# A change to a kernel

A Trainium2 kernel in Tile for eight cores. Each change is traced through the code before it is run; then its result is given, and at the end why.

## The inputs

From the reference program:

~~~python
kernel_name = 'mk_conv_preact_d1_conv_nchw32_7370de'
_drawn_inputs = setup_float32
def setup_float32(seed: int = 0):
    np.random.seed(seed)
    _w = jnp.asarray
    def _rec_inputs():
        import jax
        import jax.numpy as jnp
        _gk = jax.random.key(0)
        x = 1.508e-05 + 1 * jax.random.normal(jax.random.fold_in(_gk, 1), (8, 32, 512, 512), jnp.float32)
        return x
    x = _rec_inputs()
    def _L0_conv_setup():
        import jax, jax.numpy as jnp
        import numpy as np
        LEVELS = 3
        def _wavelet_pyramid(x, levels=LEVELS):
            B, C, H, W = x.shape
            k1 = jnp.array([0.25, 0.5, 0.25], dtype=x.dtype)
            K = jnp.outer(k1, k1)[None, None]
            result = x
            for level in range(levels):
                sh, sw = (H // 2 ** level, W // 2 ** level)
                if min(sh, sw) <= 2:
                    break
                temp = result[:, :, :sh, :sw].reshape(B * C, 1, sh, sw)
                approx = jax.lax.conv_general_dilated(temp, K, window_strides=(1, 1), padding='SAME', dimension_numbers=('NCHW', 'OIHW', 'NCHW'))
                down = approx[:, :, ::2, ::2][:, :, :sh // 2, :sw // 2]
                result = result.at[:, :, :sh // 2, :sw // 2].set(down.reshape(B, C, sh // 2, sw // 2))
            return result
        key = jax.random.key(0)
        x = jax.random.normal(key, (8, 32, 512, 512), dtype=jnp.float32)
        return {'x': x}
    _L0_conv_all = _L0_conv_setup()
    _L0_conv_in = {k: v for k, v in _L0_conv_all.items() if k in ()}
    del _L0_conv_all
    return {
        "x": x,
    }
def setup_float32(seed=0):
    import zlib
    import numpy as np
    out = dict(_drawn_inputs(seed))
    spreads = {}
    factors = {}
    for name, (base, spread) in spreads.items():
        noise = np.random.default_rng([zlib.crc32(name.encode()), seed]).standard_normal(out[name].shape)
        drawn = base * np.exp(spread * noise) if base else spread * noise
        out[name] = jnp.asarray(drawn.astype(out[name].dtype))
    for name, factor in factors.items():
        out[name] = (out[name] * factor).astype(out[name].dtype)
    return out
def setup_inputs():
    return {k: jnp.asarray(v).astype(jnp.bfloat16) for k, v in setup_float32(0).items()}
~~~

## The kernel

This version passes the check below.

~~~python
import numpy as np
from concourse import mybir
import concourse.bass as bass
from concourse.replica_groups import get_cc_xor_peer_info
GROUPS = [list(range(8))]
K = 2
XB = 3
PF = 2
N0 = 3
T = 20
HEAD = 3
COUNT = {1: 20, 4: 20, 5: 20, 2: 17, 3: 16, 6: 16, 7: 16}
ORDER = [1, 4, 5, 2, 3, 6, 7]
EPS = 1e-5
BF, F32 = mybir.dt.bfloat16, mybir.dt.float32
ALU = mybir.AluOpType
ACT = mybir.ActivationFunctionType
def plan():
    g = 0
    steps = []
    for t in range(T):
        row = {}
        if t < N0:
            row[0] = g
            g += 1
        for j in ORDER:
            n, tt, m = COUNT[j] - HEAD, t - HEAD, T - HEAD
            if t < HEAD or ((tt + 1) * n) // m > (tt * n) // m:
                row[j] = g
                g += 1
        steps.append(row)
    assert g == 128, g
    return steps
def input_shard_spec():
    return {}
def low(mask, n):
    out = 0
    while n:
        b = mask & -mask
        out |= b
        mask ^= b
        n -= 1
    return out
def weight_table():
    def sel(off, limit, w):
        m = np.zeros((128, 128), np.float32)
        for c in (0, 64):
            for p in range(limit):
                src = 2 * p + off
                if src >= 0:
                    m[c + src, c + p] = w
        return m
    def keep(limit):
        m = np.zeros((128, 128), np.float32)
        for c in (0, 64):
            for p in range(limit, 64):
                m[c + p, c + p] = 1.0
        return m
    mats, at = [], {}
    def add(key, m):
        at[key] = len(mats)
        mats.append(m)
    add(("keep", 0), keep(32))
    for off in (-1, 0, 1):
        for d in (0, 1):
            if not (off == -1 and d == 0):
                add((0, off, d, 0), sel(off, 32, 0.125 if d == 0 else 0.0625))
    for lev, lim in ((1, 16), (2, 8)):
        add(("keep", lev), keep(lim))
        by = {}
        for off in (-1, 0, 1):
            for d in (0, 1):
                for e in (0, 1):
                    if off == -1 and d == 0:
                        continue
                    w = (0.5 if d == 0 else 0.25) * (0.5 if e == 0 else 0.25)
                    if (off, w) not in by:
                        by[off, w] = len(mats)
                        mats.append(sel(off, lim, w))
                    at[lev, off, d, e] = by[off, w]
    return np.concatenate(mats, axis=1), at
def taps(rows):
    lo, n = rows.start, len(rows)
    off = 0 if lo < 4 else 1
    out = [(lo, n, (2 * lo) % 8, off, 0), (lo, n, (2 * lo + 1) % 8, off, 1)]
    if lo % 4 == 0:
        out.append((lo, 1, 7, off - 1, 1))
        lo, n = lo + 1, n - 1
    if n:
        out.append((lo, n, (2 * lo - 1) % 8, off, 1))
    return out
def kernel(tc, ins, outs):
    nc = tc.nc
    x, out = ins["x"], outs[0]
    xg = x[:].flatten().rearrange("(g p f) -> g p f", g=128, p=128)
    og = out[:].flatten().rearrange("(g p f) -> g p f", g=128, p=128)
    steps = plan()
    P, SP = mybir.EngineType.Pool, mybir.EngineType.SP
    wnp, at = weight_table()
    NW = wnp.shape[1] // 128
    wdram = nc.inline_tensor(wnp.astype(mybir.dt.np(BF)) if hasattr(mybir.dt, "np") else wnp.astype(__import__("ml_dtypes").bfloat16), name="wtab")
    rowc = np.ones((128, 1), np.float32)
    rowc[0] = rowc[64] = 0.75
    cdram = nc.inline_tensor(rowc, name="rowc")
    with tc.tile_pool(name="fix", bufs=1) as fix, tc.tile_pool(name="wk", bufs=2) as wk, \
            tc.tile_pool(name="ps", bufs=1, space=bass.MemoryType.PSUM) as ps, \
            tc.tile_pool(name="ps2", bufs=2, space=bass.MemoryType.PSUM) as ps2:
        xb = [fix.tile([128, 4096], BF, name=f"xb{i}") for i in range(XB)]
        slots = {(j, k): fix.tile([128, 4096], BF, name=f"slot{j}_{k}") for j in ORDER for k in range(K)}
        W = fix.tile([128, NW * 128], BF, name="W")
        rowt = fix.tile([128, 1], F32, name="rowt")
        onesA = fix.tile([128, 128], F32, name="onesA")
        onesB = fix.tile([128, 128], F32, name="onesB")
        dn0s = [fix.tile([128, 8, 258], BF, name=f"dn0_{i}") for i in range(2)]
        dn1s = [fix.tile([128, 8, 130], BF, name=f"dn1_{i}") for i in range(2)]
        nc.vector.memset(onesA[:], 1.0 / 256)
        epst = fix.tile([128, 1], F32, name="epst")
        nc.vector.memset(epst[:], EPS)
        nc.vector.memset(onesB[:], 1.0 / (256 * 2048))
        for d in dn0s + dn1s:
            nc.vector.memset(d[:, :, 0:2], 0.0)
        def wt(key):
            i = at[key]
            return W[:, i * 128:(i + 1) * 128]
        def loads(rank, t):
            if t < T and rank in steps[t]:
                nc.sync.dma_start(out=xb[t % XB][:], in_=xg[steps[t][rank]])
        for arm in tc.SwitchCoreId([SP], n=128):
            for t in range(PF):
                loads(arm.logical % 8, t)
        nc.scalar.dma_start(out=rowt[:], in_=cdram[:])
        nc.scalar.dma_start(out=W[:], in_=wdram[:])
        def compute(t):
            xf = xb[t % XB]
            x3 = xf[:].rearrange("p (s w) -> p s w", s=8)
            dn0, dn1 = dn0s[t % 2], dn1s[t % 2]
            st = wk.tile([128, 4], F32, name="st")
            junk = wk.tile([128, 2048], BF, name="junk", bufs=1)
            nc.scalar.activation(junk[:], xf[:, 0:2048], ACT.Identity, accum_out=st[:, 2:3])
            nc.scalar.activation(junk[:], xf[:, 0:2048], ACT.Square, accum_out=st[:, 3:4])
            bs = wk.tile([128, 4, 6], F32, name="bs")
            for c in range(4):
                nc.vector.bn_stats(bs[:, c, :], xf[:, 2048 + c * 512:2560 + c * 512])
            nc.vector.bn_aggr(st[:, 0:2], bs[:].rearrange("p a b -> p (a b)"))
            nc.vector.scalar_tensor_tensor(st[:, 1:2], st[:, 0:1], st[:, 0:1], st[:, 1:2], ALU.mult, ALU.add)
            sp = ps.tile([128, 2], F32, name="sp")
            nc.tensor.matmul(sp[:], onesA[:], st[:, 0:2], start=True, stop=False)
            nc.tensor.matmul(sp[:], onesB[:], st[:, 2:4], start=False, stop=True)
            h = wk.tile([128, 8, 256], BF, name="h")
            tt = wk.tile([128, 8, 256], BF, name="tt", bufs=1)
            u0 = wk.tile([128, 8, 1], F32, name="u0")
            nc.vector.tensor_tensor(tt[:, :, 1:256], x3[:, :, 1:510:2], x3[:, :, 3:512:2], ALU.add)
            nc.vector.scalar_tensor_tensor(h[:, :, 1:256], x3[:, :, 2:512:2], 2.0, tt[:, :, 1:256], ALU.mult, ALU.add)
            nc.vector.scalar_tensor_tensor(u0[:], x3[:, :, 0:1], 2.0, x3[:, :, 1:2], ALU.mult, ALU.add)
            mv = wk.tile([128, 2], F32, name="mv")
            q = wk.tile([128, 6], F32, name="q")
            nc.vector.tensor_copy(mv[:], sp[:])
            M = mv[:, 0:1]
            nc.vector.tensor_scalar(h[:, :, 0:1], u0[:], M, None, ALU.add)
            nc.vector.scalar_tensor_tensor(q[:, 0:1], M, M, mv[:, 1:2], ALU.mult, ALU.subtract)
            nc.vector.tensor_scalar(q[:, 1:2], q[:, 0:1], -1.0, 0.0, ALU.mult, ALU.max)
            R, B, A, B0 = q[:, 2:3], q[:, 3:4], q[:, 4:5], q[:, 5:6]
            nc.scalar.activation(q[:, 0:1], q[:, 1:2], ACT.Sqrt, bias=epst[:])
            nc.vector.reciprocal(R, q[:, 0:1])
            nc.vector.tensor_scalar(B, M, R, -1.0, ALU.mult, ALU.mult)
            nc.vector.tensor_scalar(A, R, 1.0, None, ALU.add)
            nc.vector.tensor_scalar(B0, B, rowt[:], None, ALU.mult)
            y = wk.tile([128, 8, 512], BF, name="y")
            nc.vector.tensor_scalar(y[:, :, 256:512], x3[:, :, 256:512], A, B, ALU.mult, ALU.add)
            for half in range(2):
                p0 = ps2.tile([128, 4, 256], F32, name="p0")
                for r in (4 * half, 4 * half + 2):
                    o = r - 4 * half
                    nc.tensor.matmul(p0[:, o:o + 2, :], wt(("keep", 0)), x3[:, r:r + 2, 0:256], start=True, stop=False)
                    tp = taps(range(r, r + 2))
                    for i, (lo, n, pl, off, d) in enumerate(tp):
                        lo -= 4 * half
                        nc.tensor.matmul(p0[:, lo:lo + n, :], wt((0, off, d, 0)), h[:, pl:pl + 2 * n - 1:2, :],
                                         start=False, stop=i == len(tp) - 1)
                if half == 0:
                    nc.scalar.activation(dn0[:, 0:1, 2:258], p0[:, 0:1, :], ACT.Identity, bias=B0, scale=R)
                    nc.scalar.activation(dn0[:, 1:4, 2:258], p0[:, 1:4, :], ACT.Identity, bias=B, scale=R)
                else:
                    nc.scalar.activation(dn0[:, 4:8, 2:258], p0[:], ACT.Identity, bias=B, scale=R)
            nc.vector.tensor_tensor(y[:, :, 128:256], x3[:, :, 128:256], dn0[:, :, 130:258], ALU.add)
            def level(lev, src, dst, n, per):
                for r in range(0, 8, per):
                    o = dst[:, r:r + per, :]
                    nc.tensor.matmul(o, wt(("keep", lev)), src[:, r:r + per, 2:2 + n], start=True, stop=False)
                    jobs = [(e, job) for a in range(r, r + per, min(per, 4)) for job in taps(range(a, a + min(per, 4)))
                            for e in (-1, 0, 1)]
                    for i, (e, (lo, m, pl, off, d)) in enumerate(jobs):
                        nc.tensor.matmul(dst[:, lo:lo + m, :], wt((lev, off, d, abs(e))),
                                         src[:, pl:pl + 2 * m - 1:2, 2 + e:2 + e + 2 * n - 1:2],
                                         start=False, stop=i == len(jobs) - 1)
            p1 = ps.tile([128, 8, 128], F32, name="p1")
            level(1, dn0, p1, 128, 4)
            nc.scalar.copy(dn1[:, :, 2:130], p1[:])
            nc.vector.tensor_tensor(y[:, :, 64:128], x3[:, :, 64:128], dn1[:, :, 66:130], ALU.add)
            p2 = ps.tile([128, 8, 64], F32, name="p2")
            level(2, dn1, p2, 64, 8)
            nc.vector.tensor_tensor(y[:, :, 0:64], x3[:, :, 0:64], p2[:], ALU.add)
            return y
        sem_slots = [s[:] for s in slots.values()]
        with tc.collective(replica_groups=GROUPS, shared_outs=sem_slots, sems=8 * K) as cc:
            arr = {(j, k): cc.sems[i * K + k] for i, j in enumerate(ORDER) for k in range(K)}
            cred = [cc.sems[7 * K + k] for k in range(K)]
            sent = {j: 0 for j in range(8)}
            nsend = {j: sum(j in r for r in steps) for j in range(8)}
            for t, row in enumerate(steps):
                y = compute(t)
                yf = y[:].rearrange("p s w -> p (s w)")
                for arm in tc.SwitchCoreId([P, SP], n=128):
                    rank = arm.logical % 8
                    loads(rank, t + PF)
                    if rank == 0:
                        if t == 0:
                            cc.wait_entry_barrier(synchronizes=sem_slots)
                        if 0 in row:
                            nc.sync.dma_start(out=og[row[0]], in_=yf)
                        for j in ORDER:
                            if j in row:
                                k = sent[j] % K
                                sl = slots[(j, k)]
                                p = get_cc_xor_peer_info(arm.logical, j)
                                pj = get_cc_xor_peer_info(arm.logical ^ j, j)
                                cc.wait_inc(arr[(j, k)], bin(pj.peer_dma_mask).count("1"), acquire=[sl[:]])
                                nc.sync.dma_start(out=og[row[j]], in_=sl[:])
                                if sent[j] + K < nsend[j]:
                                    cc.remote_sem_update(cred[k], pid=p.peer_pid, routing_id=p.peer_routing_id,
                                                         dma_engine_mask=low(p.peer_dma_mask, 1), release=[sl[:]])
                    elif rank in row:
                        k = sent[rank] % K
                        p = get_cc_xor_peer_info(arm.logical, rank)
                        if sent[rank] >= K:
                            cc.wait_inc(cred[k], 1, block_collective=True)
                        cc.remote_dma(slots[(rank, k)][:], yf, remote_sem=arr[(rank, k)], pid=p.peer_pid,
                                      routing_id=p.peer_routing_id, dma_engine_mask=p.peer_dma_mask)
                for j in row:
                    sent[j] += 1
~~~

## The check

Each version is built for the chip and then run in the instruction-level simulator with its race detector on. The run must end, and the outputs must be finite and agree with the reference within bounds. A version can fail by a data race, a semaphore race, a deadlock, NaN or inf, wrong values, a read of memory that it has not written, or a refusal by the build. The simulator fills memory that was never written with NaN and refuses most reads of bytes that still belong to an earlier tile. Tile gives a tile its slot at its first write; tiles of one tag take their slots in the order in which the code first writes them, while other ready work may be reordered; a deadlock over slots is found when the kernel is built. The race detector takes semaphore waits and drains, with what follows from them, as order. Queue order serves between TensorE's matmuls and transposes, except in the row-tile case below; on another engine it does not order a compute instruction's write after an earlier compute instruction's read, whatever the distance. It also counts as data races, when nothing orders them, two engines on one PSUM bank and 32-partition quadrant, reads included; two matmuls from different row tiles of one tiling mode into one bank and quadrant; and two Pool instructions in which different Q7 cores both read or both write the same 16 partitions, the cores being counted from each operand's start partition. A wait on an engine's compute instruction covers its earlier compute instructions. Most reads of SBUF or PSUM bytes last written under another tensor's name are refused, padding included.

## Change 1, to the kernel above

~~~diff
--- before.py
+++ after.py
@@ -1,3 +1,4 @@
+import ml_dtypes
 import numpy as np
 from concourse import mybir
 import concourse.bass as bass
@@ -7,14 +8,15 @@
 XB = 3
 PF = 2
 N0 = 3
-T = 20
+COUNT = {1: 19, 4: 19, 5: 19, 2: 17, 3: 17, 6: 17, 7: 17}
+T = max(COUNT.values())
 HEAD = 3
-COUNT = {1: 20, 4: 20, 5: 20, 2: 17, 3: 16, 6: 16, 7: 16}
-ORDER = [1, 4, 5, 2, 3, 6, 7]
+ORDER = [1, 4, 2, 5, 3, 6, 7]
 EPS = 1e-5
 BF, F32 = mybir.dt.bfloat16, mybir.dt.float32
 ALU = mybir.AluOpType
 ACT = mybir.ActivationFunctionType
+ET = mybir.EngineType
 def plan():
     g = 0
     steps = []
@@ -42,33 +44,30 @@
         n -= 1
     return out
 def weight_table():
-    def sel(off, limit, w):
+    mats, at = [], {}
+    def sel(off, limit, w, base=0):
         m = np.zeros((128, 128), np.float32)
         for c in (0, 64):
             for p in range(limit):
-                src = 2 * p + off
-                if src >= 0:
+                src = 2 * p + off - base
+                if 0 <= src < 64:
                     m[c + src, c + p] = w
         return m
-    def keep(limit):
+    for half in (0, 1):
+        for off in (0, 1, -1):
+            for d in (0, 1):
+                if not (off == -1 and d == 0):
+                    at[0, half, off, d] = len(mats)
+                    mats.append(sel(off, 64, 0.125 if d == 0 else 0.0625, 64 * half))
+    for lev, lim in ((1, 32), (2, 16)):
         m = np.zeros((128, 128), np.float32)
         for c in (0, 64):
-            for p in range(limit, 64):
+            for p in range(lim, 64):
                 m[c + p, c + p] = 1.0
-        return m
-    mats, at = [], {}
-    def add(key, m):
-        at[key] = len(mats)
+        at["keep", lev] = len(mats)
         mats.append(m)
-    add(("keep", 0), keep(32))
-    for off in (-1, 0, 1):
-        for d in (0, 1):
-            if not (off == -1 and d == 0):
-                add((0, off, d, 0), sel(off, 32, 0.125 if d == 0 else 0.0625))
-    for lev, lim in ((1, 16), (2, 8)):
-        add(("keep", lev), keep(lim))
         by = {}
-        for off in (-1, 0, 1):
+        for off in (0, 1, -1):
             for d in (0, 1):
                 for e in (0, 1):
                     if off == -1 and d == 0:
@@ -79,44 +78,44 @@
                         mats.append(sel(off, lim, w))
                     at[lev, off, d, e] = by[off, w]
     return np.concatenate(mats, axis=1), at
-def taps(rows):
-    lo, n = rows.start, len(rows)
-    off = 0 if lo < 4 else 1
-    out = [(lo, n, (2 * lo) % 8, off, 0), (lo, n, (2 * lo + 1) % 8, off, 1)]
-    if lo % 4 == 0:
-        out.append((lo, 1, 7, off - 1, 1))
-        lo, n = lo + 1, n - 1
-    if n:
-        out.append((lo, n, (2 * lo - 1) % 8, off, 1))
-    return out
+TAPS = {0: [(0, 2, 0, 0, 0), (0, 2, 1, 0, 1), (0, 1, 3, -1, 1), (1, 1, 1, 0, 1)],
+        2: [(2, 2, 0, 1, 0), (2, 2, 1, 1, 1), (2, 1, 3, 0, 1), (3, 1, 1, 1, 1)]}
 def kernel(tc, ins, outs):
     nc = tc.nc
     x, out = ins["x"], outs[0]
-    xg = x[:].flatten().rearrange("(g p f) -> g p f", g=128, p=128)
-    og = out[:].flatten().rearrange("(g p f) -> g p f", g=128, p=128)
+    def halves(ap):
+        return ap[:].flatten().rearrange("(g c h p f) -> g h c p f", g=128, c=2, h=2, p=64)
+    xg, og = halves(x), halves(out)
     steps = plan()
-    P, SP = mybir.EngineType.Pool, mybir.EngineType.SP
+    P, SP = ET.Pool, ET.SP
     wnp, at = weight_table()
     NW = wnp.shape[1] // 128
-    wdram = nc.inline_tensor(wnp.astype(mybir.dt.np(BF)) if hasattr(mybir.dt, "np") else wnp.astype(__import__("ml_dtypes").bfloat16), name="wtab")
+    N0W = 10
+    wdram = nc.inline_tensor(wnp.astype(ml_dtypes.bfloat16), name="wtab")
     rowc = np.ones((128, 1), np.float32)
     rowc[0] = rowc[64] = 0.75
     cdram = nc.inline_tensor(rowc, name="rowc")
     with tc.tile_pool(name="fix", bufs=1) as fix, tc.tile_pool(name="wk", bufs=2) as wk, \
             tc.tile_pool(name="ps", bufs=1, space=bass.MemoryType.PSUM) as ps, \
             tc.tile_pool(name="ps2", bufs=2, space=bass.MemoryType.PSUM) as ps2:
-        xb = [fix.tile([128, 4096], BF, name=f"xb{i}") for i in range(XB)]
-        slots = {(j, k): fix.tile([128, 4096], BF, name=f"slot{j}_{k}") for j in ORDER for k in range(K)}
+        xb = [[fix.tile([128, 2048], BF, name=f"xb{i}_{h}") for h in range(2)] for i in range(XB)]
+        slots = {(j, h, k): fix.tile([128, 2048], BF, name=f"slot{j}_{h}_{k}")
+                 for j in ORDER for h in range(2) for k in range(K)}
         W = fix.tile([128, NW * 128], BF, name="W")
         rowt = fix.tile([128, 1], F32, name="rowt")
         onesA = fix.tile([128, 128], F32, name="onesA")
+        onesA0 = fix.tile([128, 128], F32, name="onesA0")
         onesB = fix.tile([128, 128], F32, name="onesB")
-        dn0s = [fix.tile([128, 8, 258], BF, name=f"dn0_{i}") for i in range(2)]
-        dn1s = [fix.tile([128, 8, 130], BF, name=f"dn1_{i}") for i in range(2)]
-        nc.vector.memset(onesA[:], 1.0 / 256)
+        dn0s = [fix.tile([128, 4, 258], BF, name=f"dn0_{i}") for i in range(2)]
+        dn1s = [fix.tile([128, 4, 130], BF, name=f"dn1_{i}") for i in range(2)]
         epst = fix.tile([128, 1], F32, name="epst")
+        warm = fix.tile([128, 1], F32, name="warm")
         nc.vector.memset(epst[:], EPS)
-        nc.vector.memset(onesB[:], 1.0 / (256 * 2048))
+        nc.scalar.activation(warm[:], epst[:], ACT.Sqrt)
+        N = 128 * 4096
+        nc.vector.memset(onesA0[:], 2560.0 / N)
+        nc.vector.memset(onesB[:], 1.0 / N)
+        nc.vector.memset(onesA[:], 2048.0 / N)
         for d in dn0s + dn1s:
             nc.vector.memset(d[:, :, 0:2], 0.0)
         def wt(key):
@@ -124,117 +123,161 @@
             return W[:, i * 128:(i + 1) * 128]
         def loads(rank, t):
             if t < T and rank in steps[t]:
-                nc.sync.dma_start(out=xb[t % XB][:], in_=xg[steps[t][rank]])
+                for h in range(2):
+                    xh = xb[t % XB][h]
+                    src = xg[steps[t][rank], h]
+                    if t == 0:
+                        for f in (0, 1024):
+                            nc.sync.dma_start(out=xh[:, f:f + 1024], in_=src[:, :, f:f + 1024])
+                    else:
+                        nc.sync.dma_start(out=xh[:], in_=src)
         for arm in tc.SwitchCoreId([SP], n=128):
-            for t in range(PF):
-                loads(arm.logical % 8, t)
-        nc.scalar.dma_start(out=rowt[:], in_=cdram[:])
-        nc.scalar.dma_start(out=W[:], in_=wdram[:])
-        def compute(t):
-            xf = xb[t % XB]
-            x3 = xf[:].rearrange("p (s w) -> p s w", s=8)
+            loads(arm.logical % 8, 0)
+        nc.sync.dma_start(out=W[:, 0:N0W * 128], in_=wdram[:, 0:N0W * 128])
+        nc.sync.dma_start(out=rowt[:], in_=cdram[:])
+        nc.sync.dma_start(out=W[:, N0W * 128:], in_=wdram[:, N0W * 128:])
+        for arm in tc.SwitchCoreId([SP], n=128):
+            loads(arm.logical % 8, 1)
+        S = {}
+        def stats(t):
+            xt, xo = xb[t % XB]
+            junk = wk.tile([128, 2048], BF, name="junk", bufs=1)
+            bs = wk.tile([128, 5, 6], F32, name="bs")
+            st = wk.tile([128, 6], F32, name="st")
+            sp = ps.tile([128, 2], F32, name="sp")
+            if t == 0:
+                act = [xt[:, 0:1024], xo[:, 1536:2048]]
+                dve = [xt[:, 1024:1536], xt[:, 1536:2048], xo[:, 0:512], xo[:, 512:1024], xo[:, 1024:1536]]
+            else:
+                act = [xo[:]]
+                dve = [xt[:, c:c + 512] for c in range(0, 2048, 512)]
+            for i, a in enumerate(act):
+                n = a.shape[1]
+                nc.scalar.activation(junk[:, 0:n], a, ACT.Identity, accum_out=st[:, 2 + 2 * i:3 + 2 * i])
+            yield
+            for i, a in enumerate(act):
+                n = a.shape[1]
+                nc.scalar.activation(junk[:, 0:n], a, ACT.Square, accum_out=st[:, 3 + 2 * i:4 + 2 * i])
+            yield
+            for i, a in enumerate(dve):
+                nc.vector.bn_stats(bs[:, i, :], a)
+            nc.vector.bn_aggr(st[:, 0:2], bs[:, 0:len(dve), :].rearrange("p a b -> p (a b)"))
+            nc.vector.scalar_tensor_tensor(st[:, 1:2], st[:, 0:1], st[:, 0:1], st[:, 1:2], ALU.mult, ALU.add)
+            yield
+            nc.tensor.matmul(sp[:], (onesA0 if t == 0 else onesA)[:], st[:, 0:2], start=True, stop=False)
+            for i in range(len(act)):
+                nc.tensor.matmul(sp[:], onesB[:], st[:, 2 + 2 * i:4 + 2 * i], start=False, stop=i == len(act) - 1)
+            S[t] = sp
+            yield
+        def body(t):
+            last = t == T - 1
+            xs = [a[:].rearrange("p (s w) -> p s w", s=4) for a in xb[t % XB]]
             dn0, dn1 = dn0s[t % 2], dn1s[t % 2]
-            st = wk.tile([128, 4], F32, name="st")
-            junk = wk.tile([128, 2048], BF, name="junk", bufs=1)
-            nc.scalar.activation(junk[:], xf[:, 0:2048], ACT.Identity, accum_out=st[:, 2:3])
-            nc.scalar.activation(junk[:], xf[:, 0:2048], ACT.Square, accum_out=st[:, 3:4])
-            bs = wk.tile([128, 4, 6], F32, name="bs")
-            for c in range(4):
-                nc.vector.bn_stats(bs[:, c, :], xf[:, 2048 + c * 512:2560 + c * 512])
-            nc.vector.bn_aggr(st[:, 0:2], bs[:].rearrange("p a b -> p (a b)"))
-            nc.vector.scalar_tensor_tensor(st[:, 1:2], st[:, 0:1], st[:, 0:1], st[:, 1:2], ALU.mult, ALU.add)
-            sp = ps.tile([128, 2], F32, name="sp")
-            nc.tensor.matmul(sp[:], onesA[:], st[:, 0:2], start=True, stop=False)
-            nc.tensor.matmul(sp[:], onesB[:], st[:, 2:4], start=False, stop=True)
-            h = wk.tile([128, 8, 256], BF, name="h")
-            tt = wk.tile([128, 8, 256], BF, name="tt", bufs=1)
+            sp = S.pop(t)
+            nxt = iter(()) if last else stats(t + 1)
+            h = [wk.tile([128, 4, 256], BF, name=f"h{i}") for i in range(2)]
+            tt = [wk.tile([128, 4, 256], BF, name=f"tt{i}", bufs=1) for i in range(2)]
             u0 = wk.tile([128, 8, 1], F32, name="u0")
-            nc.vector.tensor_tensor(tt[:, :, 1:256], x3[:, :, 1:510:2], x3[:, :, 3:512:2], ALU.add)
-            nc.vector.scalar_tensor_tensor(h[:, :, 1:256], x3[:, :, 2:512:2], 2.0, tt[:, :, 1:256], ALU.mult, ALU.add)
-            nc.vector.scalar_tensor_tensor(u0[:], x3[:, :, 0:1], 2.0, x3[:, :, 1:2], ALU.mult, ALU.add)
+            def horiz_a(i):
+                x3 = xs[i]
+                nc.vector.tensor_tensor(tt[i][:, :, 1:256], x3[:, :, 1:510:2], x3[:, :, 3:512:2], ALU.add)
+                nc.vector.scalar_tensor_tensor(u0[:, 4 * i:4 * i + 4], x3[:, :, 0:1], 2.0, x3[:, :, 1:2], ALU.mult, ALU.add)
+            def horiz_b(i):
+                nc.vector.scalar_tensor_tensor(h[i][:, :, 1:256], xs[i][:, :, 2:512:2], 2.0, tt[i][:, :, 1:256],
+                                               ALU.mult, ALU.add)
+            horiz_a(0)
             mv = wk.tile([128, 2], F32, name="mv")
             q = wk.tile([128, 6], F32, name="q")
             nc.vector.tensor_copy(mv[:], sp[:])
             M = mv[:, 0:1]
-            nc.vector.tensor_scalar(h[:, :, 0:1], u0[:], M, None, ALU.add)
+            R, B, A, B0 = q[:, 2:3], q[:, 3:4], q[:, 4:5], q[:, 5:6]
             nc.vector.scalar_tensor_tensor(q[:, 0:1], M, M, mv[:, 1:2], ALU.mult, ALU.subtract)
             nc.vector.tensor_scalar(q[:, 1:2], q[:, 0:1], -1.0, 0.0, ALU.mult, ALU.max)
-            R, B, A, B0 = q[:, 2:3], q[:, 3:4], q[:, 4:5], q[:, 5:6]
             nc.scalar.activation(q[:, 0:1], q[:, 1:2], ACT.Sqrt, bias=epst[:])
             nc.vector.reciprocal(R, q[:, 0:1])
             nc.vector.tensor_scalar(B, M, R, -1.0, ALU.mult, ALU.mult)
             nc.vector.tensor_scalar(A, R, 1.0, None, ALU.add)
+            yb = wk.tile([128, 2048], BF, name="yb")
+            yt = wk.tile([128, 2048], BF, name="yt")
+            y3 = yt[:].rearrange("p (s w) -> p s w", s=4)
+            nc.vector.tensor_scalar(yb[:], xb[t % XB][1][:], A, B, ALU.mult, ALU.add)
+            nc.scalar.activation(y3[:, :, 256:512], xs[0][:, :, 256:512], ACT.Identity, bias=B, scale=A)
+            horiz_b(0)
+            horiz_a(1)
+            horiz_b(1)
+            for i in range(2):
+                nc.vector.tensor_scalar(h[i][:, :, 0:1], u0[:, 4 * i:4 * i + 4], M, None, ALU.add)
             nc.vector.tensor_scalar(B0, B, rowt[:], None, ALU.mult)
-            y = wk.tile([128, 8, 512], BF, name="y")
-            nc.vector.tensor_scalar(y[:, :, 256:512], x3[:, :, 256:512], A, B, ALU.mult, ALU.add)
-            for half in range(2):
-                p0 = ps2.tile([128, 4, 256], F32, name="p0")
-                for r in (4 * half, 4 * half + 2):
-                    o = r - 4 * half
-                    nc.tensor.matmul(p0[:, o:o + 2, :], wt(("keep", 0)), x3[:, r:r + 2, 0:256], start=True, stop=False)
-                    tp = taps(range(r, r + 2))
-                    for i, (lo, n, pl, off, d) in enumerate(tp):
-                        lo -= 4 * half
-                        nc.tensor.matmul(p0[:, lo:lo + n, :], wt((0, off, d, 0)), h[:, pl:pl + 2 * n - 1:2, :],
-                                         start=False, stop=i == len(tp) - 1)
-                if half == 0:
+            p0 = ps2.tile([128, 4, 256], F32, name="p0")
+            for r in (0, 2):
+                jobs = [(i, job) for i in range(2) for job in TAPS[r]]
+                for n, (i, (lo, m, pl, off, d)) in enumerate(jobs):
+                    nc.tensor.matmul(p0[:, lo:lo + m, :], wt((0, i, off, d)), h[i][:, pl:pl + 2 * m - 1:2, :],
+                                     start=n == 0, stop=n == len(jobs) - 1)
+                if r == 0:
                     nc.scalar.activation(dn0[:, 0:1, 2:258], p0[:, 0:1, :], ACT.Identity, bias=B0, scale=R)
-                    nc.scalar.activation(dn0[:, 1:4, 2:258], p0[:, 1:4, :], ACT.Identity, bias=B, scale=R)
+                    nc.scalar.activation(dn0[:, 1:2, 2:258], p0[:, 1:2, :], ACT.Identity, bias=B, scale=R)
                 else:
-                    nc.scalar.activation(dn0[:, 4:8, 2:258], p0[:], ACT.Identity, bias=B, scale=R)
-            nc.vector.tensor_tensor(y[:, :, 128:256], x3[:, :, 128:256], dn0[:, :, 130:258], ALU.add)
-            def level(lev, src, dst, n, per):
-                for r in range(0, 8, per):
-                    o = dst[:, r:r + per, :]
-                    nc.tensor.matmul(o, wt(("keep", lev)), src[:, r:r + per, 2:2 + n], start=True, stop=False)
-                    jobs = [(e, job) for a in range(r, r + per, min(per, 4)) for job in taps(range(a, a + min(per, 4)))
-                            for e in (-1, 0, 1)]
-                    for i, (e, (lo, m, pl, off, d)) in enumerate(jobs):
-                        nc.tensor.matmul(dst[:, lo:lo + m, :], wt((lev, off, d, abs(e))),
-                                         src[:, pl:pl + 2 * m - 1:2, 2 + e:2 + e + 2 * n - 1:2],
-                                         start=False, stop=i == len(jobs) - 1)
-            p1 = ps.tile([128, 8, 128], F32, name="p1")
-            level(1, dn0, p1, 128, 4)
+                    nc.scalar.activation(dn0[:, 2:4, 2:258], p0[:, 2:4, :], ACT.Identity, bias=B, scale=R)
+            next(nxt, None)
+            def level(lev, src, dst, n):
+                nc.tensor.matmul(dst[:], wt(("keep", lev)), src[:, :, 2:2 + n], start=True, stop=False)
+                jobs = [(e, job) for r in (0, 2) for job in TAPS[r] for e in (-1, 0, 1)]
+                for i, (e, (lo, m, pl, off, d)) in enumerate(jobs):
+                    nc.tensor.matmul(dst[:, lo:lo + m, :], wt((lev, off, d, abs(e))),
+                                     src[:, pl:pl + 2 * m - 1:2, 2 + e:2 + e + 2 * n - 1:2],
+                                     start=False, stop=i == len(jobs) - 1)
+            p1 = ps.tile([128, 4, 128], F32, name="p1")
+            level(1, dn0, p1, 128)
             nc.scalar.copy(dn1[:, :, 2:130], p1[:])
-            nc.vector.tensor_tensor(y[:, :, 64:128], x3[:, :, 64:128], dn1[:, :, 66:130], ALU.add)
-            p2 = ps.tile([128, 8, 64], F32, name="p2")
-            level(2, dn1, p2, 64, 8)
-            nc.vector.tensor_tensor(y[:, :, 0:64], x3[:, :, 0:64], p2[:], ALU.add)
-            return y
+            next(nxt, None)
+            next(nxt, None)
+            nc.vector.tensor_tensor(y3[:, :, 128:256], xs[0][:, :, 128:256], dn0[:, :, 130:258], ALU.add)
+            nc.vector.tensor_tensor(y3[:, :, 64:128], xs[0][:, :, 64:128], dn1[:, :, 66:130], ALU.add)
+            p2 = ps.tile([128, 4, 64], F32, name="p2")
+            level(2, dn1, p2, 64)
+            nc.vector.tensor_tensor(y3[:, :, 0:64], xs[0][:, :, 0:64], p2[:], ALU.add)
+            next(nxt, None)
+            return yt, yb
         sem_slots = [s[:] for s in slots.values()]
-        with tc.collective(replica_groups=GROUPS, shared_outs=sem_slots, sems=8 * K) as cc:
-            arr = {(j, k): cc.sems[i * K + k] for i, j in enumerate(ORDER) for k in range(K)}
-            cred = [cc.sems[7 * K + k] for k in range(K)]
+        with tc.collective(replica_groups=GROUPS, shared_outs=sem_slots, sems=14 * K + 2 * K) as cc, \
+                tc.manual_schedule(engines={ET.DVE, ET.Activation, ET.PE}):
+            arr = {key: cc.sems[i] for i, key in enumerate(slots)}
+            cred = {(h, k): cc.sems[14 * K + h * K + k] for h in range(2) for k in range(K)}
             sent = {j: 0 for j in range(8)}
             nsend = {j: sum(j in r for r in steps) for j in range(8)}
+            for _ in stats(0):
+                pass
             for t, row in enumerate(steps):
-                y = compute(t)
-                yf = y[:].rearrange("p s w -> p (s w)")
+                y = body(t)
                 for arm in tc.SwitchCoreId([P, SP], n=128):
                     rank = arm.logical % 8
                     loads(rank, t + PF)
-                    if rank == 0:
-                        if t == 0:
-                            cc.wait_entry_barrier(synchronizes=sem_slots)
-                        if 0 in row:
-                            nc.sync.dma_start(out=og[row[0]], in_=yf)
-                        for j in ORDER:
-                            if j in row:
-                                k = sent[j] % K
-                                sl = slots[(j, k)]
-                                p = get_cc_xor_peer_info(arm.logical, j)
-                                pj = get_cc_xor_peer_info(arm.logical ^ j, j)
-                                cc.wait_inc(arr[(j, k)], bin(pj.peer_dma_mask).count("1"), acquire=[sl[:]])
-                                nc.sync.dma_start(out=og[row[j]], in_=sl[:])
-                                if sent[j] + K < nsend[j]:
-                                    cc.remote_sem_update(cred[k], pid=p.peer_pid, routing_id=p.peer_routing_id,
-                                                         dma_engine_mask=low(p.peer_dma_mask, 1), release=[sl[:]])
-                    elif rank in row:
-                        k = sent[rank] % K
-                        p = get_cc_xor_peer_info(arm.logical, rank)
-                        if sent[rank] >= K:
-                            cc.wait_inc(cred[k], 1, block_collective=True)
-                        cc.remote_dma(slots[(rank, k)][:], yf, remote_sem=arr[(rank, k)], pid=p.peer_pid,
-                                      routing_id=p.peer_routing_id, dma_engine_mask=p.peer_dma_mask)
+                    if rank == 0 and t == 0:
+                        cc.wait_entry_barrier(synchronizes=sem_slots)
+                    for h in (1, 0):
+                        if rank == 0:
+                            if 0 in row:
+                                nc.sync.dma_start(out=og[row[0], h], in_=y[h][:])
+                            for j in ORDER:
+                                if j in row:
+                                    k = sent[j] % K
+                                    sl = slots[(j, h, k)]
+                                    p = get_cc_xor_peer_info(arm.logical, j)
+                                    pj = get_cc_xor_peer_info(arm.logical ^ j, j)
+                                    cc.wait_inc(arr[(j, h, k)], bin(pj.peer_dma_mask).count("1"), acquire=[sl[:]])
+                                    nc.sync.dma_start(out=og[row[j], h], in_=sl[:])
+                                    if sent[j] + K < nsend[j]:
+                                        cc.remote_sem_update(cred[(h, k)], pid=p.peer_pid,
+                                                             routing_id=p.peer_routing_id,
+                                                             dma_engine_mask=low(p.peer_dma_mask, 1), release=[sl[:]])
+                        elif rank in row:
+                            k = sent[rank] % K
+                            p = get_cc_xor_peer_info(arm.logical, rank)
+                            if sent[rank] >= K:
+                                cc.wait_inc(cred[(h, k)], 1, block_collective=True)
+                            cc.remote_dma(slots[(rank, h, k)][:], y[h][:], remote_sem=arr[(rank, h, k)],
+                                          pid=p.peer_pid, routing_id=p.peer_routing_id,
+                                          dma_engine_mask=p.peer_dma_mask)
                 for j in row:
                     sent[j] += 1
~~~

### Trace

1. The hunks, in order.
   - Imports and constants: `COUNT` is 19/19/19/17/17/17/17, `T = max(COUNT.values())`, `ORDER` is permuted, and `ET` is added.
   - `weight_table`: level-0 matrices are keyed `(0, half, off, d)`, the level-0 keep is dropped, and the limits become 32 and 16.
   - `taps` becomes the `TAPS` constant.
   - `halves` gives `[g, h, c, p, f]` views. `xb` and `slots` become half tiles of [128, 2048]. `onesA0` and `warm` are added, and `dn0`/`dn1` shrink to 4 rows.
   - The first loads are split in two, W is loaded in two pieces, and both move to SP.
   - `compute` becomes the generator `stats(t)` plus `body(t)`, with tags junk, bs, st, sp, h0/h1, tt0/tt1, u0, yt, yb, p0, p1, p2.
   - The collective takes 16K = 32 semaphores, per-half arrivals and credits, and a `manual_schedule` on DVE, Activation and PE.

2. Schedule. The counts sum to 57 + 68 = 125, and `N0` = 3 gives 128, so the assert holds. T = 19, HEAD = 3, m = 16. n is 16 or 14, and the floor rule over tt = 0..15 yields exactly n. At t = 0, 1, 2 every rank has a group, rank 0 included.

3. Layout. 67108864 / 128 = 524288 elements per group, and 524288 / (2·2·64) = 2048, four image rows. Half h holds rows 256h to 256h+255 of each channel, and partition 64c + p holds rows 4p..4p+3. The DMA pairs `xh[:]` of [128, 2048] with `src` of [2, 64, 2048]. Traversal order and element counts agree, c·64 + p being the partition. The c stride is 262144 against 64·2048 = 131072, so c and p do not merge. Does the builder accept unequal ranks? The printed lines do not show such a check; this stays a residual doubt. The Trainium skill's page on DMA would take k from a slowest dimension of 2, which costs speed only.

4. Level 0 by hand. Output row 4p+s reads rows 8p+2s+{-1,0,1}.
   - s = 0: slot 0 and slot 1 of row group 2p, and slot 3 of group 2p-1. `TAPS[0]` has `(0,2,0,0,0)`, `(0,2,1,0,1)`, `(0,1,3,-1,1)`.
   - s = 1: slots 2, 3 and 1 of group 2p, from the same two pairs and `(1,1,1,0,1)`.
   - s = 2: slots 0 and 1 of 2p+1, and slot 3 of 2p, from `(2,1,3,0,1)`.
   - s = 3: slots 2, 3, 1 of 2p+1, from `(3,1,1,1,1)`.
   
   `src = 2 * p + off - base` with `0 <= src < 64` picks the half: p = 32, off = -1 gives 63 in half 0 and a rejection in half 1. Row p = 0, off = -1 is absent, and `B0` with 0.75 on partitions 0 and 64 compensates. Every other row has its three taps.

5. Are all p0 columns started? Each `r` opens with n == 0, job `(lo, 2, 0, ...)`, covering 2·256 fp32 = 512, one full bank. The later m = 1 jobs add inside that bank. r = 0 and r = 2 use different banks, so the second `start` clears nothing of the first. This agrees with the Trainium skill's PSUM page, where a first matmul clears one bank's bits.

6. Levels 1 and 2. p1 is 4·128 fp32 = one bank, and one keep matmul starts all of it. Limit 32 gives src up to 63; limit 16 gives at most 31. Columns for e = 1 end at 2+1+254 = 257 of 258 in dn0 and 129 of 130 in dn1. e = -1 starts at column 1, zeroed by the memset of 0:2. Outputs: y columns 128:256 from dn0 130:258, 64:128 from dn1 66:130, 0:64 from p2. Bottom rows are only A·x + B, written whole into `yb`; the top right is the ACT write with `scale=A, bias=B`. Columns 0..511 of `yt` are all written.

7. Weight slots. Level 0 makes 2·5 = 10 matrices, equal to `N0W`. Each later level has 1 + 3 + 3 + 2 = 9, so NW = 28, and the two W pieces cover 0:1280 and 1280:3584.

8. Statistics. At t = 0, ACT takes 1024 + 512 and DVE 5·512 = 2560, total 4096 without overlap. `onesA0` = 2560/N fits. Later trips take 2048 + 2048 with `onesA` = 2048/N. st columns 2..5 are written for two ACT pieces and read as 2:4 and 4:6; for one piece only 2:4 are read. `bs` is read to `len(dve)`, so the unwritten fifth chunk is not touched.

9. Generator trips. `stats` yields after Identity, Square, bn and matmul; `body` calls `next` four times. `S[t] = sp` precedes the fourth yield, so `S.pop(t)` finds it in the next body. stats(0) is exhausted by the loop; at t = 18 the iterator is empty. Could fixed order deadlock on `sp`, which has one slot? body(t) reads sp(t) with `tensor_copy(mv[:], sp[:])` before stats(t+1) issues its matmuls. junk has no reader, and tt0/tt1 are read in `horiz_b` before the next body's `horiz_a`. yt and yb have two slots, and their DMAs at t-2 precede in the code. No cycle arises from these.

10. xb. body(t) reads xb[t%3], stats(t+1) reads xb[(t+1)%3], and step t loads into xb[(t+2)%3], last read in body(t-1). The load comes after those readers in the code, so Tile's dependency tracking supplies the wait. First trips 0 and 1 are loaded up front and 2 at step 0, so none is unwritten; later idle ranks recompute finite stale data.

11. Space. PSUM: sp 1, p0 2·2, p1 1, p2 1, together 7 of 8 banks. SBUF stays near 187 KB, with slots 28·4096 equal to the former 14·8192.

12. Semaphores. The 28 slot keys map to sems 0..27, credits to 28..31. For rank 1, half 1: sends 0 and 1 go free on k = 0, 1; send 2 waits `cred[(1,0)]`, raised by rank 0 after it stored arrival 0; send 18 waits for the credit of 16, and 16 + 2 < 19 issues it. Credit 17 is not issued and not awaited. Can two arrivals meet one wait? Send s+2 on a slot follows the credit, which follows the wait for s, so no. Credits are separated by half too, so h = 1 cannot satisfy h = 0.

13. Cross-core order. Rank 0 waits for all h = 1 arrivals, then h = 0; senders issue h = 1, then h = 0. A send at step t needs only credits from earlier rank-0 steps. No circular wait appears. The barrier still precedes rank 0's first slot use.

14. Engines. ACT and DVE both write `yt`, but in disjoint columns. p0 is read by ACT alone, sp by DVE, p1 by ACT, p2 by DVE, each with Tile ordering against PE. All operands start at partition 0.

15. Weighing. No certain fault was found. The riskiest new access is the stats(t+1) matmul into the single sp slot, closed by the earlier `tensor_copy(mv[:], sp[:])`. The remaining doubt is builder acceptance of the [128, 2048] against [2, 64, 2048] DMA. The forecast is that the version passes.

Verdict before the run: it passes the check (chance of passing: 77 in 100).

### Result

The version passed the check.

## Why change 1 passed

A near version read memory that it had not written, or went out of bounds:

~~~text
concourse.bass_interp.WorkerFailure: Worker process crashed during simulation: 1 (exit code 1), 2 (exit code 1), 3 (exit code 1), 4 (exit code 1), 5 (exit code 1), 6 (exit code 1), 7 (exit code 1), 8 (exit code 1)
Worker 1 raised RuntimeError: Attempt to read data for sbuf tensor xb1_0_108 (id: 8) accessed memory that's uninitialized
(The other workers' errors are in this exception's `raised`, and on stderr.)
~~~

From that version to this one:

~~~diff
--- before.py
+++ after.py
@@ -137,4 +137,6 @@
         nc.sync.dma_start(out=rowt[:], in_=cdram[:])
         nc.sync.dma_start(out=W[:, N0W * 128:], in_=wdram[:, N0W * 128:])
+        for arm in tc.SwitchCoreId([SP], n=128):
+            loads(arm.logical % 8, 1)
         S = {}
         def stats(t):
@@ -251,6 +253,4 @@
                 for arm in tc.SwitchCoreId([P, SP], n=128):
                     rank = arm.logical % 8
-                    if t == 0:
-                        loads(rank, 1)
                     loads(rank, t + PF)
                     if rank == 0 and t == 0:
~~~

The weakest place is the look-ahead: `body(0)` runs `stats(1)` through `next(nxt, None)`, so buffer 1 is read during trip 0, while the in-loop `loads(rank, t + PF)` fills only buffer 2 and is written after `body(0)`. Buffer 1 is kept right by the second `for arm in tc.SwitchCoreId([SP], n=128): loads(arm.logical % 8, 1)`, which stands before `stats` is defined.

The near version lacked those two lines and put `loads(rank, 1)` under `if t == 0:` after `y = body(t)`. There the reads `dve = [xt[:, c:c + 512] ...]` come before any write in program order, so Tile has no producer for them to wait on. Its message names `xb1_0_108`, likely the `bn_stats` read; the message does not name the instruction. Workers 1 to 8 all crashed.

Later trips are safe: buffer 2 is loaded at trip 0 after `body(0)` and first read by `stats(2)` inside `body(1)`; at trip t the reload targets the buffer last read in `body(t-1)`. The deciding rule comes from the check as printed: never-written memory may as a rule not be read. That an SBUF read waits only on earlier writes follows from Tile's tracing of accesses in code order.

On a chip. No chip run of this version is shown, and a pass in the simulator leaves that open.

The trace in hindsight. The forecast was right. Step 10 decided it: trips 0 and 1 are loaded up front and trip 2 at step 0, each before the `stats` call that reads it. Step 15 ranked the sp slot as the riskiest access, while the near run points at xb.

Step 1 is false in "and both move to SP" as said of the first loads: those were already on `nc.sync`; only `W` and `rowt` moved, from `nc.scalar`. The other counts hold: 57 + 68 + 3 = 128, 28 weight slots, 7 PSUM banks, 32 semaphores.

The pass settles the doubt of step 3, the [128, 2048] against [2, 64, 2048] DMA. No second fault was named.

To carry over. When a change moves part of the next trip's work into the current trip, check for the first trips that each buffer's load stands in the code before its new, earlier reader.
